# A change to a kernel

A Trainium2 kernel in raw Bass. Each change is traced through the code before it is run; then its result is given, and at the end why.

## The inputs

From the reference program:

~~~python
kernel_name = 'mk_macaron_d2_jaxref_r8_a4b6ee'
~~~

The reference program's inputs, by name, type and shape:

~~~text
L0_attn_x: float32 [8, 512, 128]
L0_attn_ema_out: float32 [128]
L0_attn_logit_decay: float32 []
L0_attn_log_tau: float32 []
L0_attn_log_blend: float32 []
L0_attn_logit_blend_seq: float32 []
L0_ffn_gate_w: float32 [128, 8]
L0_ffn_gate_b: float32 [8]
L0_ffn_w1: float32 [8, 128, 512]
L0_ffn_b1: float32 [8, 512]
L0_ffn_w2: float32 [8, 512, 128]
L0_ffn_b2: float32 [8, 128]
L1_attn_u: float32 [128]
L1_attn_W: float32 [384, 128]
L1_attn_b: float32 [384]
L1_attn_gamma: float32 [128]
L1_attn_beta: float32 [128]
L1_ffn_router_w: float32 [128, 8]
L1_ffn_w0_kernel: float32 [8, 128, 688]
L1_ffn_w1_kernel: float32 [8, 128, 688]
L1_ffn_wo_kernel: float32 [8, 688, 128]
~~~

## The kernel

This version passes the check below. Parts that the changes do not touch are left out, as marked.

~~~python
from contextlib import ExitStack
import concourse.bass as bass
from concourse import mybir
F32 = mybir.dt.float32
F16 = mybir.dt.float16
F32R = mybir.dt.float32r
BF16 = mybir.dt.bfloat16
I32 = mybir.dt.int32
U32 = mybir.dt.uint32
ALU = mybir.AluOpType
ACT = mybir.ActivationFunctionType
AX = mybir.AxisListType.X
P = 128
D = 128
B, T = 8, 512
NT = B * T // P
TPB = T // P
E = 8
LN_EPS = 1e-5
# ... lines 20 to 29 left out
CH = 128
NCH = T // CH
def flat(ap):
    return ap.rearrange("p a b -> p (a b)")
def after(eng, sem, value):
    if not (isinstance(value, int) and value <= 0):
        eng.wait_ge(sem, value)
def twice_each(eng, n, body):
    for u in range(2):
        body(0, u)
    with eng.Fori(1, n) as i:
        for u in range(2):
            body(i, u)
class Chain:
    def __init__(self, eng, sem):
        self.eng, self.sem, self.n = eng, sem, 0
    def __call__(self, instruction):
        self.n += 1
        instruction.then_inc(self.sem, 1)
        self.eng.wait_ge(self.sem, self.n)
class Stage:
    used = []
    def __init__(self, nc, ctx, name):
        self.nc, self.ctx, self.name = nc, ctx, name
    def sb(self, name, shape, dt=F32):
        return self.ctx.enter_context(self.nc.sbuf_tensor(f"{self.name}_{name}", shape, dt))
    def ps(self, name, shape, dt=F32):
        return self.ctx.enter_context(self.nc.psum_tensor(f"{self.name}_{name}", shape, dt))
    def sem(self, name):
        handle = self.nc.alloc_semaphore(f"{self.name}_{name}")
        Stage.used.append(handle)
        return handle
    def block(self):
        return self.ctx.enter_context(self.nc.Block())
def recycle(nc):
    nc.clear_and_free_semaphores(list(Stage.used))
    Stage.used.clear()
    nc.all_engine_barrier()
# ... lines 68 to 74 stand in the diff
        wrows = st.sb("wrows", [P, 3, D])
        scal = st.sb("scal", [P, 8])
        nscal = st.sb("nscal", [P, 8])
        ema = st.sb("ema", [P, 4])
        pt = st.ps("pt", [P, 512])
# ... lines 80 to 86 stand in the diff
        s_sum = st.sem("sum")
        s_act = st.sem("act")
        s_vec = st.sem("vec")
        block = st.block()
        LOADS = 16 * 12
        @block.sync
        def _(sp):
            sp.dma_start(k.X[:, :, :], dram.x.rearrange("b (j p) d -> p (b j) d", p=P)).then_inc(s_load, 16)
            sp.dma_start(k.GW0[:, :], dram.gate_w).then_inc(s_load, 16)
            sp.dma_start(k.RW1[:, :], dram.router_w).then_inc(s_load, 16)
            sp.dma_start(k.GB0[0:1, 0, :], dram.gate_b.rearrange("(a e) -> a e", a=1)).then_inc(s_load, 16)
            sp.dma_start(k.B2[0:1, :], dram.b2.rearrange("(a e) d -> a (e d)", a=1)).then_inc(s_load, 16)
            sp.dma_start(bcol[:, :], dram.b1.rearrange("e (c p) -> (e c) p", p=P)).then_inc(s_load, 16)
            sp.dma_start(wrows[:, :, :], dram.W.rearrange("(c p) d -> p c d", p=P)).then_inc(s_load, 16)
            with nc.allow_non_contiguous_dma("a few columns of one word"):
                sp.dma_start(ema[:, 0:1], dram.ema.rearrange("(p a) -> p a", a=1)).then_inc(s_load, 16)
                cols = k.COLS[:, :]
                sp.dma_start(cols[:, 0:1], dram.u.rearrange("(p a) -> p a", a=1)).then_inc(s_load, 16)
                sp.dma_start(cols[:, 1:2], dram.gamma.rearrange("(p a) -> p a", a=1)).then_inc(s_load, 16)
                sp.dma_start(cols[:, 2:3], dram.beta.rearrange("(p a) -> p a", a=1)).then_inc(s_load, 16)
                sp.dma_start(cols[:, 3:6], dram.b.rearrange("(c p) -> p c", p=P)).then_inc(s_load, 16)
            sp.wait_ge(s_zero, 1)
            rows = 16 * P
# ... lines 110 to 117 stand in the diff
                act.dma_start(scal[:, n:n + 1], name.rearrange("(a e) -> a e", a=1).to_broadcast([P, 1]))\
                   .then_inc(s_act, 16)
            act.wait_ge(s_act, 48)
            nc.scalar.activation(nscal[:, 0:1], scal[:, 0:1], ACT.Exp).then_inc(s_act, 1)
            nc.scalar.activation(nscal[:, 1:3], scal[:, 1:3], ACT.Exp, scale=-1.0).then_inc(s_act, 1)
            act.wait_ge(s_tr, 1)
            nc.scalar.copy(k.B1T[:, :], pt[:, 0:E * FC0]).then_inc(s_act, 1)
            nc.scalar.copy(k.WT[:, :], pt[:, P:P + 3 * P]).then_inc(s_act, 1)
            act.wait_ge(s_sum, 1)
            nc.scalar.activation(ema[:, 2:3], pe_[:, 0:1], ACT.Sqrt).then_inc(s_act, 1)
        @block.gpsimd
        def _(pool):
            nc.gpsimd.memset(k.IDENT[:, :], 1.0).then_inc(s_iota, 1)
            nc.gpsimd.memset(k.TRIU[:, :], 1.0).then_inc(s_iota, 1)
            nc.gpsimd.memset(k.ONESB[:, :], 1.0).then_inc(s_iota, 1)
# ... lines 133 to 138 stand in the diff
            nc.gpsimd.iota(ids[:, 1, :], pattern=[[0, NT]], base=0, channel_multiplier=1).then_inc(s_iota, 1)
# ... lines 140 to 146 stand in the diff
                                    base=0, pattern=[[1, P]], channel_multiplier=-1).then_inc(s_pool, 1)
            nc.gpsimd.affine_select(out=k.PAST[:, :], in_=k.PAST[:, :], compare_op=ALU.is_gt,
                                    fill=-4.0, base=0, pattern=[[-1, P]], channel_multiplier=1).then_inc(s_pool, 1)
            nc.gpsimd.memset(k.FIRST[0:1, 0:NT:TPB], 0.0).then_inc(s_pool, 1)
            nc.gpsimd.memset(k.RESET[:, 0:E * NT:NT], 0.0).then_inc(s_pool, 1)
        @block.vector
        def _(dve):
            link = Chain(dve, s_vec)
            nc.vector.memset(zeros[:, :], 0.0).then_inc(s_zero, 1)
# ... lines 156 to 173 left out
        def _(pe):
            pe.wait_ge(s_load, LOADS)
            pe.wait_ge(s_pool, 5)
            nc.tensor.transpose(pt[:, 0:E * FC0], bcol[:, :], k.IDENT[0:E * FC0, 0:E * FC0])
            for c in range(3):
                last = nc.tensor.transpose(pt[:, P + c * P:P + (c + 1) * P], wrows[:, c, :], k.IDENT[:, :])
# ... lines 180 to 295 stand in the diff
    link(nc.vector.tensor_reduce(w.m[:, :], L, AX, ALU.max))
    link(nc.vector.tensor_tensor(w.p[:, :, :], L, over(w.m[:, :]), ALU.subtract))
    dve.wait_ge(s_exp, 1)
    link(nc.vector.tensor_reduce(w.m[:, :], w.q[:, :, :], AX, ALU.add))
    link(nc.vector.reciprocal(w.r[:, :], w.m[:, :]))
# ... lines 301 to 309 left out
class Work:
    def __init__(self, st):
        self.p, self.q, self.s = (st.sb(n, [P, NT, E]) for n in "pqs")
        self.m, self.r, self.a, self.b, self.c, self.g = (st.sb("v" + n, [P, NT]) for n in "mrabcg")
def route0(nc, name, k):
    with ExitStack() as ctx:
        st = Stage(nc, ctx, name)
# ... lines 317 to 320 left out
        NB = 4
# ... lines 322 to 326 left out
        s_vec = st.sem("vec")
# ... lines 328 to 330 left out
        s_use = st.sem("use")
        block = st.block()
        @block.scalar
        def _(act):
            act.wait_ge(s_vec, 2)
            nc.scalar.activation(w.q[:, :, :], w.p[:, :, :], ACT.Exp).then_inc(s_exp, 1)
# ... lines 337 to 383 left out
def experts0(nc, name, k, dram, delta):
    with ExitStack() as ctx:
        st = Stage(nc, ctx, name)
# ... lines 387 to 397 left out
        s_tr = st.sem("tr")
        s_xt = st.sem("xt")
# ... lines 400 to 404 left out
        block = st.block()
        @block.sync
        def _(sp):
            def load(i, u):
                e = 2 * i + u
                after(sp, s_dn, e - 1)
                sp.dma_start(w1[u][:, :], dram.w1[bass.ds(e, 1), :, :].rearrange("a d f -> (a d) f"))\
                  .then_inc(s_w[u], 16)
                sp.dma_start(w2[u][:, :, :], dram.w2[bass.ds(e, 1), :, :].rearrange("a (c p) d -> p (a c) d", p=P))\
                  .then_inc(s_w[u], 16)
            twice_each(sp, E // 2, load)
# ... lines 416 to 425 stand in the diff
                                             out_offset=bass.IndirectOffsetOnAxis(ap=k.SLOT_ROW[0:CAP0, 1, e:e + 1],
                                                                                  axis=0),
                                             in_=eo[0:CAP0, e, :], in_offset=None, bounds_check=NT * P - 1,
                                             oob_is_err=False).then_inc(s_sca, 16)
        @block.tensor
        def _(pe):
            pe.wait_ge(s_gat, 16 * E)
            for e in range(E):
                last = nc.tensor.transpose(psX[:, e // 4, (e % 4) * CAP0:(e % 4 + 1) * CAP0], xe[0:CAP0, e, :],
# ... lines 435 to 437 left out
            def expert(i, u):
                e = 2 * i + u
                pe.wait_ge(s_w[u], 32 * (i + 1))
                for c in range(FC0):
                    last = nc.tensor.matmul(psA[u][:, c * CAP0:(c + 1) * CAP0], w1[u][:, c * P:(c + 1) * P],
# ... lines 443 to 448 left out
                for c in range(FC0):
                    last = nc.tensor.matmul(psB[u][0:CAP0, 0:D], hid[u][:, c, :], w2[u][:, c, :],
# ... lines 451 to 454 left out
        def _(act):
            def gelu(i, u):
                e = 2 * i + u
                after(act, s_dn, e - 1)
                act.wait_ge(s_up, e + 1)
                for c in range(FC0):
                    nc.scalar.activation(hid[u][:, c, :], psA[u][:, c * CAP0:(c + 1) * CAP0], ACT.Gelu_apprx_tanh,
                                         bias=k.B1T[:, bass.ds(e * FC0 + c, 1)]).then_inc(s_hid, 1)
            twice_each(act, E // 2, gelu)
        @block.vector
        def _(dve):
            dve.wait_ge(s_tr, 1)
            for h in range(2):
                nc.vector.tensor_copy(xet[:, h * 4 * CAP0:(h + 1) * 4 * CAP0], psX[:, h, 0:4 * CAP0]).then_inc(s_xt, 1)
            def evacuate(i, u):
                e = 2 * i + u
                dve.wait_ge(s_dn, e + 1)
                nc.vector.tensor_copy(eo[0:CAP0, bass.ds(e, 1), :].rearrange("p a d -> p (a d)"),
                                      psB[u][0:CAP0, 0:D]).then_inc(s_eo, 1)
            twice_each(dve, E // 2, evacuate)
# ... lines 475 to 485 stand in the diff
        seq = st.sb("seq", [P, NT])
        fam = st.sb("fam", [P, NT])
        em = st.sb("em", [P, NT])
        att = st.sb("att", [P, NT])
# ... lines 490 to 612 stand in the diff
        w = Work(st)
# ... lines 614 to 623 left out
        NB = 4
# ... lines 625 to 627 left out
        psM = st.ps("psM", [P, 512])
        s_hot = st.sem("hot")
        s_use = st.sem("use")
        psC = st.ps("psC", [P, 2, NT * E])
        psN = st.ps("psN", [P, 512])
        s_vec = st.sem("vec")
        s_exp = st.sem("exp")
# ... lines 635 to 640 stand in the diff
            nc.scalar.activation(w.q[:, :, :], w.p[:, :, :], ACT.Exp).then_inc(s_exp, 1)
        @block.vector
        def _(dve):
            link = Chain(dve, s_vec)
# ... lines 645 to 718 left out
def experts1(nc, name, k, dram, delta):
    with ExitStack() as ctx:
        st = Stage(nc, ctx, name)
# ... lines 722 to 744 left out
        s_tr = st.sem("tr")
# ... lines 746 to 757 left out
        block = st.block()
# ... lines 759 to 771 left out
        def _(sp):
# ... lines 773 to 787 left out
        def _(pool):
            def gather(n):
                e, h = n // 2, n % 2
                if n >= 2:
                    pool.wait_ge(s_tr, n - 1)
                for g in range(HALF):
                    col = (h * HALF + g) * E + e
                    nc.gpsimd.indirect_dma_start(
                        out=xe[h][:, g, :], out_offset=None, in_=dram.normed[:, :],
                        in_offset=bass.IndirectOffsetOnAxis(ap=k.SRC_ROW[:, col:col + 1], axis=0))\
                      .then_inc(s_xe[h], 16)
            def scatter(n):
# ... lines 800 to 802 left out
                for g in range(HALF):
                    col = (h * HALF + g) * E + e
                    pool.wait_ge(s_eo, HALF * n + g + 1)
                    nc.gpsimd.indirect_dma_start(
# ... lines 807 to 817 stand in the diff
        @block.tensor
        def _(pe):
            def turn(n, e, h):
                pe.wait_ge(s_xe[h], 16 * HALF * (e + 1))
                after(pe, s_xl, n)
                for g in range(HALF):
                    last = nc.tensor.transpose(psX[:, g * CAP1:(g + 1) * CAP1], xe[h][:, g, :], k.IDENT[:, :])
                last.then_inc(s_tr, 1)
# ... lines 826 to 836 left out
            def turn_back(n):
                pe.wait_ge(s_et, n + 1)
                after(pe, s_eo, HALF * n)
                for g in range(HALF):
                    last = nc.tensor.transpose(psO[:, g * P:(g + 1) * P], eot[:, g * CAP1:(g + 1) * CAP1],
                                               k.IDENT[:, :])
                last.then_inc(s_op, 1)
            def unit(n, e, u, h, last):
# ... lines 845 to 958 left out
def attention1(nc, name, k):
    with ExitStack() as ctx:
        st = Stage(nc, ctx, name)
# ... lines 962 to 965 left out
        S = [st.sb(f"S{u}", [P, CH + 1, B, 3]) for u in range(2)]
        HB = B // 2
# ... lines 968 to 975 left out
        s_tr = st.sem("tr")
        s_x = st.sem("x")
        block = st.block()
        XT = k.XT[:, :].rearrange("p (b t) -> p b t", b=B)
        STEPS = CH + 1
# ... lines 981 to 1048 left out
        def _(dve):
# ... lines 1050 to 1076 left out
            dve.wait_ge(s_tr, NCH)
            for b in range(B):
                add_piece(NCH - 1, b)
def store(nc, k, out, left):
    with ExitStack() as ctx:
        st = Stage(nc, ctx, "store")
        s_out = st.sem("out")
        fold = Fold(nc, st, k, *left) if left is not None else None
        block = st.block()
# ... lines 1086 to 1104 stand in the diff
            u, W, b, gamma, beta, router_w, w0k, w1k, wok, out):
    dram = Names()
    dram.x, dram.ema, dram.log_tau, dram.log_blend, dram.logit_blend_seq = x, ema, log_tau, log_blend, logit_blend_seq
    dram.gate_w, dram.gate_b, dram.w1, dram.b1, dram.w2, dram.b2 = gate_w, gate_b, w1, b1, w2, b2
    dram.u, dram.W, dram.b, dram.gamma, dram.beta = u, W, b, gamma, beta
    dram.router_w, dram.w0k, dram.w1k, dram.wok = router_w, w0k, w1k, wok
    dram.normed = nc.dram_tensor("normed", (B * T, D), F32).ap()
    dram.delta0 = [nc.dram_tensor(f"delta{n}", (B * T, D), F32).ap() for n in range(2)]
    dram.delta1 = [nc.dram_tensor(f"delta_b{n}", (B * T, D), F32).ap() for n in range(2)]
    with ExitStack() as ctx:
# ... lines 1115 to 1125 stand in the diff
        k.ONES = st.sb("ONES", [P, P])
        k.IDENTB = st.sb("IDENTB", [P, P], BF16)
        k.PAST = st.sb("PAST", [P, P], BF16)
        k.FIRST = st.sb("FIRST", [P, NT])
# ... lines 1130 to 1133 left out
        k.GW0 = st.sb("GW0", [P, E])
        k.RW1 = st.sb("RW1", [P, E])
        k.GB0 = st.sb("GB0", [1, NT, E])
# ... lines 1137 to 1139 left out
        k.COLS = st.sb("COLS", [P, 8])
        k.SCAL = st.sb("SCAL", [P, 8])
        k.EMA = st.sb("EMA", [P, 2])
        k.GATE0 = st.sb("GATE0", [P, NT])
        k.SLOT_ROW = st.sb("SLOT_ROW", [P, 2, E], U32)
        k.SRC_ROW = st.sb("SRC_ROW", [P, B * E], U32)
        k.DST_ROW = st.sb("DST_ROW", [P, B * E], U32)
# ... lines 1147 to 1180 stand in the diff
        'L1_attn_u', 'L1_attn_W', 'L1_attn_b', 'L1_attn_gamma', 'L1_attn_beta',
        'L1_ffn_router_w', 'L1_ffn_w0_kernel', 'L1_ffn_w1_kernel', 'L1_ffn_wo_kernel']
_OUT = (B, T, D)
# ... lines 1184 to 1198 left out
~~~

## The check

Each version is built for the chip and then run in the instruction-level simulator with its race detector on. The run must end, and the outputs must be finite and agree with the reference within bounds. A version can fail by a data race, a semaphore race, a deadlock, NaN or inf, wrong values, a read of memory that it has not written, or a refusal by the build. The simulator fills memory that was never written with NaN and refuses most reads of bytes that still belong to an earlier tile. The race detector takes semaphore waits and drains, with what follows from them, as order. Queue order serves between TensorE's matmuls and transposes, except in the row-tile case below; on another engine it does not order a compute instruction's write after an earlier compute instruction's read, whatever the distance. It also counts as data races, when nothing orders them, two engines on one PSUM bank and 32-partition quadrant, reads included; two matmuls from different row tiles of one tiling mode into one bank and quadrant; and two Pool instructions in which different Q7 cores both read or both write the same 16 partitions, the cores being counted from each operand's start partition. A wait on an engine's compute instruction covers its earlier compute instructions. Most reads of SBUF or PSUM bytes last written under another tensor's name are refused, padding included.

## Change 1, to the kernel above

~~~diff
--- before.py
+++ after.py
@@ -68,7 +68,7 @@
 def setup(nc, k, dram):
     with ExitStack() as ctx:
         st = Stage(nc, ctx, "set")
-        zeros = st.sb("zeros", [P, 16 * D])
+        zeros = k.ZEROS
         iota = st.sb("iota", [P, E * CAP1], I32)
         ids = st.sb("ids", [P, 3, NT], I32)
         bcol = st.sb("bcol", [E * FC0, P])
@@ -80,7 +80,7 @@
         pe_ = st.ps("pe", [P, 512])
         s_load = st.sem("load")
         s_zero = st.sem("zero")
-        s_zdma = st.sem("zdma")
+        k.s_zeroed = st.sem("zeroed")
         s_pool = st.sem("pool")
         s_iota = st.sem("iota")
         s_tr = st.sem("tr")
@@ -110,8 +110,7 @@
             for y in dram.delta0 + dram.delta1:
                 for n in range(NT // 16):
                     sp.dma_start(y[n * rows:(n + 1) * rows, :].rearrange("(p a) d -> p (a d)", p=P),
-                                 zeros[:, :]).then_inc(s_zdma, 16)
-            sp.wait_ge(s_zdma, 16 * 4 * (NT // 16))
+                                 zeros[:, :]).then_inc(k.s_zeroed, 16)
         @block.scalar
         def _(act):
             for n, name in enumerate((dram.log_tau, dram.log_blend, dram.logit_blend_seq)):
@@ -133,6 +132,7 @@
             nc.gpsimd.memset(k.ONES[:, :], 1.0).then_inc(s_iota, 1)
             nc.gpsimd.memset(k.PAST[:, :], 0.0).then_inc(s_iota, 1)
             nc.gpsimd.memset(k.FIRST[:, :], -4.0).then_inc(s_iota, 1)
+            nc.gpsimd.memset(k.COLS[:, 6:7], LN_EPS).then_inc(s_iota, 1)
             nc.gpsimd.memset(k.RESET[:, :], 1.0).then_inc(s_iota, 1)
             nc.gpsimd.iota(iota[:, :], pattern=[[1, E * CAP1]], base=0, channel_multiplier=0).then_inc(s_iota, 1)
             nc.gpsimd.iota(ids[:, 0, :], pattern=[[1, NT]], base=0, channel_multiplier=0).then_inc(s_iota, 1)
@@ -140,7 +140,7 @@
             nc.gpsimd.iota(ids[:, 2, :], pattern=[[0, NT]], base=1, channel_multiplier=0).then_inc(s_iota, 1)
             for e in range(E):
                 nc.gpsimd.memset(k.RANK[:, e:e + 1], float(E - e)).then_inc(s_iota, 1)
-            pool.wait_ge(s_iota, 11 + E)
+            pool.wait_ge(s_iota, 12 + E)
             nc.gpsimd.affine_select(out=k.IDENT[:, :], in_=k.IDENT[:, :], compare_op=ALU.is_equal, fill=0.0,
                                     base=0, pattern=[[-1, P]], channel_multiplier=1).then_inc(s_pool, 1)
             nc.gpsimd.affine_select(out=k.TRIU[:, :], in_=k.TRIU[:, :], compare_op=ALU.is_ge, fill=0.0,
@@ -180,116 +180,169 @@
             last.then_inc(s_tr, 1)
             pe.wait_ge(s_vec, 3)
             nc.tensor.matmul(pe_[:, 0:1], k.ONES[:, :], ema[:, 1:2], start=True, stop=True).then_inc(s_sum, 1)
-def statistics(nc, dve, link, k, s_bn, fold=None):
-    for t in range(NT):
-        if fold is not None:
-            fold(t)
-        nc.vector.bn_stats(k.BN[:, t, :], k.X[:, t, :]).then_inc(s_bn, 1)
-    dve.wait_ge(s_bn, NT)
-    link(nc.vector.tensor_tensor(k.ST[:, 0, :], k.BN[:, :, 1], k.BN[:, :, 4], ALU.add))
-    link(nc.vector.tensor_tensor(k.ST[:, 1, :], k.BN[:, :, 1], k.BN[:, :, 4], ALU.subtract))
-    link(nc.vector.tensor_tensor(k.ST[:, 2, :], k.BN[:, :, 2], k.BN[:, :, 5], ALU.add))
-    link(nc.vector.tensor_scalar(k.MEAN[:, :], k.ST[:, 0, :], 0.5, None, ALU.mult))
-    link(nc.vector.tensor_tensor(k.ST[:, 0, :], k.ST[:, 1, :], k.ST[:, 1, :], ALU.mult))
-    link(nc.vector.tensor_scalar(k.ST[:, 2, :], k.ST[:, 2, :], 1.0 / D, LN_EPS, ALU.mult, ALU.add))
-    link(nc.vector.scalar_tensor_tensor(out=k.VARE[:, :], in0=k.ST[:, 0, :], scalar=0.25, in1=k.ST[:, 2, :],
-                                        op0=ALU.mult, op1=ALU.add))
+GROUPS = [slice(g * 8, (g + 1) * 8) for g in range(NT // 8)]
+QUADS = 2
+def tiles_of(group):
+    return list(range(NT))[group]
 class Fold:
-    def __init__(self, nc, st, k, delta, gate):
-        self.nc, self.k, self.delta, self.gate = nc, k, delta, gate
+    def __init__(self, nc, st, k, delta, gate, groups=GROUPS):
+        self.nc, self.k, self.delta, self.gate, self.groups = nc, k, delta, gate, groups
         self.y = st.sb("y", [P, NT, D])
-        self.s_y = [st.sem(f"y{q}") for q in range(4)]
+        self.s_y = [st.sem(f"y{g}") for g in range(len(groups))]
         self.s_f = st.sem("f")
     def load(self, sp):
-        n = NT // 4
-        for q in range(4):
-            sp.dma_start(self.y[:, q * n:(q + 1) * n, :],
-                         self.delta[q * n * P:(q + 1) * n * P, :].rearrange("(t p) d -> p t d", p=P))\
-              .then_inc(self.s_y[q], 16)
-    def add(self, dve, t, wait):
+        for g, group in enumerate(self.groups):
+            sp.dma_start(self.y[:, group, :], self.delta.rearrange("(t p) d -> p t d", p=P)[:, group, :])\
+              .then_inc(self.s_y[g], 16)
+    def add(self, dve, g):
+        nc, k, group = self.nc, self.k, self.groups[g]
+        dve.wait_ge(self.s_y[g], 16)
+        if self.gate is None:
+            for q in range(QUADS):
+                quad = slice(group.start + 4 * q * (group.step or 1), group.start + (4 * q + 3) * (group.step or 1) + 1,
+                             group.step)
+                nc.vector.tensor_tensor(k.X[:, quad, :], k.X[:, quad, :], self.y[:, quad, :], ALU.add)\
+                  .then_inc(self.s_f, 4)
+        else:
+            for t in tiles_of(group):
+                nc.vector.scalar_tensor_tensor(out=k.X[:, t, :], in0=self.y[:, t, :], scalar=self.gate[:, t:t + 1],
+                                               in1=k.X[:, t, :], op0=ALU.mult, op1=ALU.add).then_inc(self.s_f, 1)
+class Norm:
+    def __init__(self, nc, st, k, xn, groups=GROUPS, fold=None):
+        self.nc, self.k, self.xn, self.groups, self.fold = nc, k, xn, groups, fold
+        self.s_bn = st.sem("bn")
+        self.s_mv = st.sem("mv")
+        self.s_std = st.sem("std")
+        self.s_rs = st.sem("rs")
+        self.s_nb = st.sem("nb")
+        self.s_xv = st.sem("xv")
+        self.s_xa = st.sem("xa")
+    MV = 7
+    def vector(self, dve):
         nc, k = self.nc, self.k
-        if t % (NT // 4) == 0:
-            dve.wait_ge(self.s_y[t // (NT // 4)], 16)
-        if self.gate is not None:
-            nc.vector.scalar_tensor_tensor(out=k.X[:, t, :], in0=self.y[:, t, :], scalar=self.gate[:, t:t + 1],
-                                           in1=k.X[:, t, :], op0=ALU.mult, op1=ALU.add).then_inc(self.s_f, 1)
-        elif t % TPB == 0:
-            nc.vector.tensor_tensor(k.X[:, t:t + TPB, :], k.X[:, t:t + TPB, :], self.y[:, t:t + TPB, :], ALU.add)\
-              .then_inc(self.s_f, TPB)
-        if wait:
-            dve.wait_ge(self.s_f, t + 1 if self.gate is not None else t - t % TPB + TPB)
-def normalize(nc, name, k, delta=None, gate=None, weights=None, rows=None, keep_t=None, bias=None):
+        for g in range(len(self.groups) + 1):
+            if g < len(self.groups):
+                if self.fold is not None:
+                    self.fold.add(dve, g)
+                for n, t in enumerate(tiles_of(self.groups[g])):
+                    if self.fold is not None and (self.fold.gate is not None or n % 4 == 0):
+                        dve.wait_ge(self.fold.s_f, 8 * g + n + (1 if self.fold.gate is not None else 4))
+                    nc.vector.bn_stats(k.BN[:, t, :], k.X[:, t, :]).then_inc(self.s_bn, 1)
+            if g >= 1:
+                group = self.groups[g - 1]
+                dve.wait_ge(self.s_std, g)
+                nc.vector.reciprocal(k.RSTD[:, group], k.STD[:, group]).then_inc(self.s_rs, 1)
+                dve.wait_ge(self.s_rs, g)
+                for t in tiles_of(group)[0::2]:
+                    nc.vector.tensor_scalar(self.xn[:, t, :], k.X[:, t, :], k.MEAN[:, t:t + 1], k.RSTD[:, t:t + 1],
+                                            ALU.subtract, ALU.mult).then_inc(self.s_xv, 1)
+    def gpsimd(self, pool):
+        nc, k, tt = self.nc, self.k, self.nc.gpsimd.tensor_tensor
+        for g, group in enumerate(self.groups):
+            mean_e, var_e, mean_o, var_o = (k.BN[:, group, i] for i in (1, 2, 4, 5))
+            dif, var, both = k.DIF[:, group], k.VAR[:, group], k.BOTH[:, group]
+            n = self.MV * g
+            pool.wait_ge(self.s_bn, 8 * (g + 1))
+            tt(dif, mean_e, mean_o, ALU.subtract).then_inc(self.s_mv, 1)
+            tt(var, var_e, var_o, ALU.add).then_inc(self.s_mv, 1)
+            tt(both, mean_e, mean_o, ALU.add).then_inc(self.s_mv, 1)
+            pool.wait_ge(self.s_mv, n + 3)
+            tt(dif, dif, dif, ALU.mult).then_inc(self.s_mv, 1)
+            nc.gpsimd.tensor_scalar(k.MEAN[:, group], both, 0.5, None, ALU.mult).then_inc(self.s_mv, 1)
+            pool.wait_ge(self.s_mv, n + 5)
+            nc.gpsimd.tensor_scalar(dif, dif, D / 4.0, None, ALU.mult).then_inc(self.s_mv, 1)
+            pool.wait_ge(self.s_mv, n + 6)
+            tt(var, var, dif, ALU.add).then_inc(self.s_mv, 1)
+            nc.gpsimd.tensor_scalar(both, k.MEAN[:, group], -1.0, None, ALU.mult).then_inc(self.s_nb, 1)
+            pool.wait_ge(self.s_nb, 2 * g + 1)
+            pool.wait_ge(self.s_rs, g + 1)
+            tt(k.NBIAS[:, group], both, k.RSTD[:, group], ALU.mult).then_inc(self.s_nb, 1)
+    def root(self, act, g):
+        group = self.groups[g]
+        act.wait_ge(self.s_mv, self.MV * (g + 1))
+        self.nc.scalar.activation(self.k.STD[:, group], self.k.VAR[:, group], ACT.Sqrt, scale=1.0 / D,
+                                  bias=self.k.COLS[:, 6:7]).then_inc(self.s_std, 1)
+    def odd_tiles(self, act, g):
+        k = self.k
+        act.wait_ge(self.s_nb, 2 * (g + 1))
+        for t in tiles_of(self.groups[g])[1::2]:
+            self.nc.scalar.activation(self.xn[:, t, :], k.X[:, t, :], ACT.Identity, scale=k.RSTD[:, t:t + 1],
+                                      bias=k.NBIAS[:, t:t + 1]).then_inc(self.s_xa, 1)
+    def wait_quad(self, eng, q):
+        eng.wait_ge(self.s_xv, 2 * (q + 1))
+        eng.wait_ge(self.s_xa, 2 * (q + 1))
+def normalize(nc, name, k, delta=None, gate=None, weights=None, rows=None, keep_t=None, bias=None, groups=GROUPS):
     with ExitStack() as ctx:
         st = Stage(nc, ctx, name)
-        xn = st.sb("xn", [P, NT, D])
+        xn = k.xn
         xts = [st.sb(f"xts{u}", [P, T]) for u in range(2)]
         psT = [st.ps(f"psT{u}", [P, T]) for u in range(3)]
-        s_vec = st.sem("vec")
-        s_bn = st.sem("bn")
-        s_std = st.sem("std")
-        s_xn = st.sem("xn")
-        s_store = st.sem("store")
         s_tr = st.sem("tr")
         s_xt = st.sem("xt")
         s_lg = st.sem("lg")
-        fold = Fold(nc, st, k, delta, gate) if delta is not None else None
+        fold = Fold(nc, st, k, delta, gate, groups) if delta is not None else None
+        norm = Norm(nc, st, k, xn, groups, fold)
+        QUADS_ALL = QUADS * len(groups)
+        quads = [tiles_of(g)[4 * q:4 * q + 4] for g in groups for q in range(QUADS)]
         block = st.block()
         @block.vector
         def _(dve):
-            link = Chain(dve, s_vec)
-            statistics(nc, dve, link, k, s_bn, None if fold is None else lambda t: fold.add(dve, t, True))
-            dve.wait_ge(s_std, 1)
-            link(nc.vector.reciprocal(k.RSTD[:, :], k.ST[:, 0, :]))
-            for t in range(NT):
-                nc.vector.tensor_scalar(xn[:, t, :], k.X[:, t, :], k.MEAN[:, t:t + 1], k.RSTD[:, t:t + 1],
-                                        ALU.subtract, ALU.mult).then_inc(s_xn, 1)
+            norm.vector(dve)
+        @block.gpsimd
+        def _(pool):
+            norm.gpsimd(pool)
         @block.scalar
         def _(act):
-            act.wait_ge(s_vec, 7)
-            nc.scalar.activation(k.ST[:, 0, :], k.VARE[:, :], ACT.Sqrt).then_inc(s_std, 1)
-            for b in range(B):
-                if keep_t is None and b >= 2:
-                    act.wait_ge(s_lg, b - 1)
-                act.wait_ge(s_tr, b + 1)
+            def copy(q):
+                if keep_t is None and q >= 2:
+                    act.wait_ge(s_lg, q - 1)
+                act.wait_ge(s_tr, q + 1)
                 if keep_t is None:
-                    nc.scalar.copy(xts[b % 2][:, :], psT[b % 3][:, :]).then_inc(s_xt, 1)
+                    nc.scalar.copy(xts[q % 2][:, :], psT[q % 3][:, :]).then_inc(s_xt, 1)
                 else:
-                    nc.scalar.activation(keep_t[:, b * T:(b + 1) * T], psT[b % 3][:, :], ACT.Identity,
-                                         bias=k.COLS[:, 2:3], scale=k.COLS[:, 1:2]).then_inc(s_xt, 1)
+                    b, ch = quads[q][0] // TPB, quads[q][0] % TPB
+                    nc.scalar.activation(
+                        keep_t[:, :].rearrange("p (b t) -> p b t", b=B)[:, b:b + 4, ch * P:(ch + 1) * P],
+                        psT[q % 3][:, :].rearrange("p (b t) -> p b t", b=4), ACT.Identity,
+                        bias=k.COLS[:, 2:3], scale=k.COLS[:, 1:2]).then_inc(s_xt, 1)
+            norm.root(act, 0)
+            for g in range(len(groups)):
+                norm.odd_tiles(act, g)
+                if g + 1 < len(groups):
+                    norm.root(act, g + 1)
+                for q in range(QUADS * g, QUADS * (g + 1)):
+                    copy(q)
         @block.sync
         def _(sp):
             if fold is not None:
                 fold.load(sp)
             if rows is not None:
-                for b in range(B):
-                    sp.wait_ge(s_xn, TPB * (b + 1))
-                    sp.dma_start(rows[b * T:(b + 1) * T, :].rearrange("(j p) d -> p j d", p=P),
-                                 xn[:, b * TPB:(b + 1) * TPB, :]).then_inc(s_store, 16)
-                sp.wait_ge(s_store, 16 * B)
+                for q in range(QUADS_ALL):
+                    norm.wait_quad(sp, q)
+                    sp.dma_start(rows[q * T:(q + 1) * T, :].rearrange("(j p) d -> p j d", p=P),
+                                 xn[:, q * TPB:(q + 1) * TPB, :]).then_inc(k.s_rows, 16)
         @block.tensor
         def _(pe):
             if bias is not None:
                 nc.tensor.matmul(k.psL[:, 0:NT * E], k.ONES[0:1, :], bias, start=True, stop=False,
                                  skip_group_check=True)
-            def logits(b):
-                pe.wait_ge(s_xt, b + 1)
-                for j in range(TPB):
-                    t = b * TPB + j
-                    last = nc.tensor.matmul(k.psL[:, t * E:(t + 1) * E], xts[b % 2][:, j * P:(j + 1) * P],
+            def logits(q):
+                pe.wait_ge(s_xt, q + 1)
+                for j, t in enumerate(quads[q]):
+                    last = nc.tensor.matmul(k.psL[:, t * E:(t + 1) * E], xts[q % 2][:, j * P:(j + 1) * P],
                                             weights, start=bias is None, stop=True, skip_group_check=True)
                 last.then_inc(s_lg, 1)
-            for b in range(B):
-                pe.wait_ge(s_xn, TPB * (b + 1))
-                if b >= 3:
-                    pe.wait_ge(s_xt, b - 2)
-                for j in range(TPB):
-                    last = nc.tensor.transpose(psT[b % 3][:, j * P:(j + 1) * P], xn[:, b * TPB + j, :],
-                                               k.IDENT[:, :])
+            for q in range(QUADS_ALL):
+                norm.wait_quad(pe, q)
+                if q >= 3:
+                    pe.wait_ge(s_xt, q - 2)
+                for j, t in enumerate(quads[q]):
+                    last = nc.tensor.transpose(psT[q % 3][:, j * P:(j + 1) * P], xn[:, t, :], k.IDENT[:, :])
                 last.then_inc(s_tr, 1)
-                if weights is not None and b >= 1:
-                    logits(b - 1)
+                if weights is not None and q >= 1:
+                    logits(q - 1)
             if weights is not None:
-                logits(B - 1)
+                logits(QUADS_ALL - 1)
 def softmax_over_experts(nc, dve, link, k, w, s_exp):
     L = k.psL[:, 0:NT * E].rearrange("p (t e) -> p t e", e=E)
     over = lambda v: v.unsqueeze(2).to_broadcast([P, NT, E])
@@ -416,10 +469,12 @@
             sp.wait_ge(s_sca, 16 * E)
         @block.gpsimd
         def _(pool):
+            pool.wait_ge(k.s_rows, 16 * B)
             for e in range(E):
                 nc.gpsimd.indirect_dma_start(out=xe[0:CAP0, e, :], out_offset=None, in_=dram.normed[:, :],
                                              in_offset=bass.IndirectOffsetOnAxis(ap=k.SLOT_ROW[0:CAP0, 0, e:e + 1],
                                                                                  axis=0)).then_inc(s_gat, 16)
+            pool.wait_ge(k.s_zeroed, 16 * 4 * (NT // 16))
             for e in range(E):
                 pool.wait_ge(s_eo, e + 1)
                 nc.gpsimd.indirect_dma_start(out=delta[:, :],
@@ -475,11 +530,10 @@
 def attention0(nc, name, k, delta, gate):
     with ExitStack() as ctx:
         st = Stage(nc, ctx, name)
-        xns = [st.sb(f"xns{u}", [P, TPB, D]) for u in range(2)]
-        gos = [st.sb(f"gos{u}", [P, TPB, D]) for u in range(2)]
-        sq = st.sb("sq", [P, TPB, D])
+        xn = st.sb("xn", [P, NT, D])
         go = st.sb("go", [P, NT, D])
-        ons = [st.sb(f"ons{u}", [P, TPB, D]) for u in range(2)]
+        on = st.sb("on", [P, NT, D])
+        sq = st.sb("sq", [P, 2, D])
         ont = [st.sb(f"ont{u}", [P, T]) for u in range(2)]
         ss = st.sb("ss", [P, NT])
         rn = st.sb("rn", [P, NT])
@@ -490,123 +544,164 @@
         psT = [st.ps(f"psT{u}", [P, T]) for u in range(2)]
         psM = [st.ps(f"psM{j}", [P, T]) for j in range(TPB)]
         psE = st.ps("psE", [P, 512])
-        s_vec = st.sem("vec")
-        s_std = st.sem("std")
-        s_xn = st.sem("xn")
         s_go = st.sem("go")
-        s_sq = st.sem("sq")
         s_ss = st.sem("ss")
-        s_cp = st.sem("cp")
         s_nrm = st.sem("nrm")
+        s_rn = st.sem("rn")
         s_on = st.sem("on")
         s_tr = st.sem("tr")
         s_ot = st.sem("ot")
         s_sim = st.sem("sim")
         s_max = st.sem("max")
+        s_vec = st.sem("vec")
         s_nov = st.sem("nov")
         s_x = st.sem("x")
-        s_bn = st.sem("bn")
+        STEPS = 5
+        PARTS = [range(0, 2), range(2, B)]
+        cols = [slice(p[0] * TPB, (p[-1] + 1) * TPB) for p in PARTS]
+        halves = [slice(h * NT // 2, (h + 1) * NT // 2) for h in range(2)]
         fold = Fold(nc, st, k, delta, gate)
+        norm = Norm(nc, st, k, xn, GROUPS, fold)
         block = st.block()
         @block.sync
         def _(sp):
             fold.load(sp)
+        @block.gpsimd
+        def _(pool):
+            norm.gpsimd(pool)
         @block.vector
         def _(dve):
+            norm.vector(dve)
+            def inverse(n):
+                dve.wait_ge(s_nrm, n + 1)
+                nc.vector.tensor_scalar(rn[:, cols[n]], rn[:, cols[n]], 1e-12, None, ALU.max).then_inc(s_rn, 1)
+                dve.wait_ge(s_rn, 2 * n + 1)
+                nc.vector.reciprocal(rn[:, cols[n]], rn[:, cols[n]]).then_inc(s_rn, 1)
+            def largest(b):
+                for t in range(b * TPB, (b + 1) * TPB):
+                    dve.wait_ge(s_sim, t + 1)
+                    nc.vector.tensor_reduce(seq[:, t:t + 1], psM[t % TPB][:, 0:(t % TPB + 1) * P], AX, ALU.max)\
+                      .then_inc(s_max, 1)
             link = Chain(dve, s_vec)
-            statistics(nc, dve, link, k, s_bn, lambda t: fold.add(dve, t, True))
-            dve.wait_ge(s_std, 1)
-            link(nc.vector.reciprocal(k.RSTD[:, :], k.ST[:, 0, :]))
-            def norm(i, u):
-                b = 2 * i + u
-                after(dve, s_go, b - 1)
-                for j in range(TPB):
-                    t = b * TPB + j
-                    nc.vector.tensor_scalar(xns[u][:, j, :], k.X[:, t, :], k.MEAN[:, bass.ds(t, 1)],
-                                            k.RSTD[:, bass.ds(t, 1)], ALU.subtract, ALU.mult).then_inc(s_xn, 1)
-                dve.wait_ge(s_go, b + 1)
-                after(dve, s_ss, b)
-                nc.vector.tensor_tensor(sq[:, :, :], gos[u][:, :, :], gos[u][:, :, :], ALU.mult).then_inc(s_sq, 1)
-                dve.wait_ge(s_sq, b + 1)
-                nc.vector.tensor_reduce(ss[:, bass.ds(b * TPB, TPB)], sq[:, :, :], AX, ALU.add).then_inc(s_ss, 1)
-            twice_each(dve, B // 2, norm)
-            dve.wait_ge(s_nrm, 1)
-            link(nc.vector.tensor_scalar(rn[:, :], rn[:, :], 1e-12, None, ALU.max))
-            link(nc.vector.reciprocal(rn[:, :], rn[:, :]))
-            dve.wait_ge(s_cp, B)
-            def similar(i, u):
-                b = 2 * i + u
-                after(dve, s_tr, b - 1)
-                for j in range(TPB):
-                    t = b * TPB + j
-                    nc.vector.tensor_scalar(ons[u][:, j, :], go[:, t, :], rn[:, bass.ds(t, 1)], None,
-                                            ALU.mult).then_inc(s_on, 1)
-                for j in range(TPB):
-                    dve.wait_ge(s_sim, b * TPB + j + 1)
-                    nc.vector.tensor_reduce(seq[:, bass.ds(b * TPB + j, 1)], psM[j][:, 0:(j + 1) * P], AX, ALU.max)\
-                      .then_inc(s_max, 1)
-            twice_each(dve, B // 2, similar)
-            dve.wait_ge(s_max, NT)
-            link(nc.vector.tensor_copy(em[:, :], psE[:, 0:NT]))
-            link(nc.vector.tensor_tensor(fam[:, :], em[:, :], k.FIRST[:, :], ALU.add))
-            link(nc.vector.tensor_tensor(seq[:, :], seq[:, :], fam[:, :], ALU.max))
-            link(nc.vector.tensor_scalar(fam[:, :], em[:, :], k.SCAL[:, 4:5], None, ALU.mult))
-            link(nc.vector.scalar_tensor_tensor(out=fam[:, :], in0=seq[:, :], scalar=k.SCAL[:, 2:3], in1=fam[:, :],
-                                                op0=ALU.mult, op1=ALU.add))
-            dve.wait_ge(s_nov, 1)
-            link(nc.vector.tensor_scalar(att[:, :], att[:, :], k.SCAL[:, 1:2], k.SCAL[:, 3:4], ALU.mult, ALU.add))
-            with dve.Fori(0, NT // 8) as i:
-                for u in range(8):
-                    t = i * 8 + u
-                    nc.vector.scalar_tensor_tensor(out=k.X[:, t, :], in0=go[:, t, :], scalar=att[:, bass.ds(t, 1)],
-                                                   in1=k.X[:, t, :], op0=ALU.mult, op1=ALU.add).then_inc(s_x, 1)
+            def familiar(h):
+                c = halves[h]
+                dve.wait_ge(s_max, NT // 2 * (h + 1))
+                link(nc.vector.tensor_tensor(fam[:, c], psE[:, c], k.FIRST[:, c], ALU.add))
+                link(nc.vector.tensor_tensor(seq[:, c], seq[:, c], fam[:, c], ALU.max))
+                link(nc.vector.tensor_scalar(em[:, c], psE[:, c], k.SCAL[:, 4:5], None, ALU.mult))
+                link(nc.vector.scalar_tensor_tensor(out=fam[:, c], in0=seq[:, c], scalar=k.SCAL[:, 2:3],
+                                                    in1=em[:, c], op0=ALU.mult, op1=ALU.add))
+            def attended(h):
+                c = halves[h]
+                dve.wait_ge(s_nov, h + 1)
+                link(nc.vector.tensor_scalar(att[:, c], att[:, c], k.SCAL[:, 1:2], k.SCAL[:, 3:4], ALU.mult, ALU.add))
+            def add(t):
+                nc.vector.scalar_tensor_tensor(out=k.X[:, t, :], in0=go[:, t, :], scalar=att[:, t:t + 1],
+                                               in1=k.X[:, t, :], op0=ALU.mult, op1=ALU.add).then_inc(s_x, 1)
+            inverse(0)
+            largest(0)
+            inverse(1)
+            for b in range(1, B):
+                largest(b)
+                if b == B // 2 - 1:
+                    familiar(0)
+                if b == B // 2:
+                    attended(0)
+                if b >= B // 2 and b < B - 1:
+                    for t in range((b - B // 2) * 6, min((b - B // 2 + 1) * 6, NT // 2)):
+                        add(t)
+            familiar(1)
+            attended(1)
+            for t in range(NT // 2, NT):
+                add(t)
         @block.scalar
         def _(act):
-            act.wait_ge(s_vec, 7)
-            nc.scalar.activation(k.ST[:, 0, :], k.VARE[:, :], ACT.Sqrt).then_inc(s_std, 1)
-            def gelu(i, u):
-                b = 2 * i + u
-                after(act, s_cp, b - 1)
-                after(act, s_sq, b - 1)
-                act.wait_ge(s_xn, TPB * (b + 1))
-                nc.scalar.activation(gos[u][:, :, :], xns[u][:, :, :], ACT.Gelu_apprx_tanh).then_inc(s_go, 1)
-            twice_each(act, B // 2, gelu)
-            act.wait_ge(s_ss, B)
-            nc.scalar.activation(rn[:, :], ss[:, :], ACT.Sqrt).then_inc(s_nrm, 1)
-            def turned(i, u):
-                b = 2 * i + u
-                after(act, s_sim, (b - 1) * TPB)
+            def gelu(b):
+                norm.wait_quad(act, b)
+                nc.scalar.activation(go[:, b * TPB:(b + 1) * TPB, :], xn[:, b * TPB:(b + 1) * TPB, :],
+                                     ACT.Gelu_apprx_tanh).then_inc(s_go, 1)
+            def length(b):
+                act.wait_ge(s_go, b + 1)
+                for t in range(b * TPB, (b + 1) * TPB):
+                    if t >= 2:
+                        act.wait_ge(s_ss, t - 1)
+                    nc.scalar.activation(sq[:, t % 2, :], go[:, t, :], ACT.Square, accum_out=ss[:, t:t + 1])\
+                      .then_inc(s_ss, 1)
+            def root(n):
+                act.wait_ge(s_ss, cols[n].stop)
+                nc.scalar.activation(rn[:, cols[n]], ss[:, cols[n]], ACT.Sqrt).then_inc(s_nrm, 1)
+            def unit(b):
+                for t in range(b * TPB, (b + 1) * TPB):
+                    nc.scalar.activation(on[:, t, :], go[:, t, :], ACT.Identity, scale=rn[:, t:t + 1])\
+                      .then_inc(s_on, 1)
+            def turned(b):
+                if b >= 2:
+                    act.wait_ge(s_sim, (b - 1) * TPB)
                 act.wait_ge(s_tr, b + 1)
-                nc.scalar.copy(ont[u][:, :], psT[u][:, :]).then_inc(s_ot, 1)
-            twice_each(act, B // 2, turned)
-            act.wait_ge(s_vec, 15)
-            nc.scalar.activation(att[:, :], fam[:, :], ACT.Exp, scale=k.SCAL[:, 0:1]).then_inc(s_nov, 1)
-        @block.gpsimd
-        def _(pool):
-            def copy(i, u):
-                b = 2 * i + u
-                pool.wait_ge(s_go, b + 1)
-                nc.gpsimd.tensor_copy(go[:, bass.ds(b * TPB, TPB), :], gos[u][:, :, :]).then_inc(s_cp, 1)
-            twice_each(pool, B // 2, copy)
+                nc.scalar.copy(ont[b % 2][:, :], psT[b % 2][:, :]).then_inc(s_ot, 1)
+            norm.root(act, 0)
+            for g in range(len(GROUPS)):
+                norm.odd_tiles(act, g)
+                if g + 1 < len(GROUPS):
+                    norm.root(act, g + 1)
+            gelu(0)
+            gelu(1)
+            length(0)
+            length(1)
+            root(0)
+            gelu(2)
+            act.wait_ge(s_rn, 2)
+            unit(0)
+            gelu(3)
+            unit(1)
+            turned(0)
+            length(2)
+            length(3)
+            for b in range(4, B):
+                gelu(b)
+                if b == 5:
+                    turned(1)
+                if b >= 5:
+                    length(b - 1)
+            length(B - 1)
+            root(1)
+            act.wait_ge(s_rn, 4)
+            for b in range(2, B + 1):
+                if b < B:
+                    unit(b)
+                if b >= 3:
+                    turned(b - 1)
+                if b == 6:
+                    act.wait_ge(s_vec, STEPS - 1)
+                    nc.scalar.activation(att[:, halves[0]], fam[:, halves[0]], ACT.Exp, scale=k.SCAL[:, 0:1])\
+                      .then_inc(s_nov, 1)
+            act.wait_ge(s_vec, 2 * STEPS - 1)
+            nc.scalar.activation(att[:, halves[1]], fam[:, halves[1]], ACT.Exp, scale=k.SCAL[:, 0:1])\
+              .then_inc(s_nov, 1)
         @block.tensor
         def _(pe):
-            def batch(i, u):
-                b = 2 * i + u
+            def turn(b):
                 pe.wait_ge(s_on, TPB * (b + 1))
-                after(pe, s_ot, b - 1)
+                if b >= 2:
+                    pe.wait_ge(s_ot, b - 1)
                 for j in range(TPB):
-                    last = nc.tensor.transpose(psT[u][:, j * P:(j + 1) * P], ons[u][:, j, :], k.IDENT[:, :])
+                    last = nc.tensor.transpose(psT[b % 2][:, j * P:(j + 1) * P], on[:, b * TPB + j, :],
+                                               k.IDENT[:, :])
                 last.then_inc(s_tr, 1)
+            turn(0)
+            for b in range(B):
+                if b + 1 < B:
+                    turn(b + 1)
                 pe.wait_ge(s_ot, b + 1)
                 for j in range(TPB):
-                    n = (j + 1) * P
-                    after(pe, s_max, (b - 1) * TPB + j + 1)
-                    mine = ont[u][:, j * P:(j + 1) * P]
-                    nc.tensor.matmul(psM[j][:, 0:n], mine, ont[u][:, 0:n], start=True, stop=False)
+                    t, n = b * TPB + j, (j + 1) * P
+                    if b >= 1:
+                        pe.wait_ge(s_max, t - TPB + 1)
+                    mine = ont[b % 2][:, j * P:(j + 1) * P]
+                    nc.tensor.matmul(psM[j][:, 0:n], mine, ont[b % 2][:, 0:n], start=True, stop=False)
                     nc.tensor.matmul(psM[j][:, n - P:n], k.IDENTB[:, :], k.PAST[:, :], start=False, stop=True)
-                    nc.tensor.matmul(psE[:, bass.ds(b * TPB + j, 1)], mine, k.EMA[:, 0:1], start=True, stop=True,
+                    nc.tensor.matmul(psE[:, t:t + 1], mine, k.EMA[:, 0:1], start=True, stop=True,
                                      skip_group_check=True).then_inc(s_sim, 1)
-            twice_each(pe, B // 2, batch)
 def route1(nc, name, k):
     with ExitStack() as ctx:
         st = Stage(nc, ctx, name)
@@ -635,6 +730,9 @@
         s_cnt = st.sem("cnt")
         block = st.block()
         over = lambda v: v.unsqueeze(2).to_broadcast([P, NT, E])
+        @block.sync
+        def _(sp):
+            sp.wait_ge(k.s_rows, 16 * B)
         @block.scalar
         def _(act):
             act.wait_ge(s_vec, 2)
@@ -807,11 +905,13 @@
                         out=delta[:, :], out_offset=bass.IndirectOffsetOnAxis(ap=k.DST_ROW[:, col:col + 1], axis=0),
                         in_=eo[h][:, g, :], in_offset=None, bounds_check=B * T - 1, oob_is_err=False,
                         compute_op=ALU.add).then_inc(s_sc[h], 16)
-            gather(0)
-            gather(1)
+            AHEAD = 4
+            pool.wait_ge(k.s_rows, 16 * B)
+            for n in range(AHEAD):
+                gather(n)
             for n in range(2 * E):
-                if n + 2 < 2 * E:
-                    gather(n + 2)
+                if n + AHEAD < 2 * E:
+                    gather(n + AHEAD)
                 scatter(n)
             for h in range(2):
                 pool.wait_ge(s_sc[h], 16 * HALF * E)
@@ -1086,19 +1186,18 @@
         @block.vector
         def _(dve):
             if fold is not None:
-                for t in range(NT):
-                    fold.add(dve, t, False)
+                for g in range(len(GROUPS)):
+                    fold.add(dve, g)
         @block.sync
         def _(sp):
             if fold is not None:
                 fold.load(sp)
-            n = NT // 4
             o = out.rearrange("b (j p) d -> p (b j) d", p=P)
-            for q in range(4):
+            for g, group in enumerate(GROUPS):
                 if fold is not None:
-                    sp.wait_ge(fold.s_f, n * (q + 1))
-                sp.dma_start(o[:, n * q:n * (q + 1), :], k.X[:, n * q:n * (q + 1), :]).then_inc(s_out, 16)
-            sp.wait_ge(s_out, 64)
+                    sp.wait_ge(fold.s_f, 8 * (g + 1))
+                sp.dma_start(o[:, group, :], k.X[:, group, :]).then_inc(s_out, 16)
+            sp.wait_ge(s_out, 16 * len(GROUPS))
 class Names:
     pass
 def macaron(nc, x, ema, log_tau, log_blend, logit_blend_seq, gate_w, gate_b, w1, b1, w2, b2,
@@ -1115,11 +1214,10 @@
         st = Stage(nc, ctx, "k")
         k = Names()
         k.X = st.sb("X", [P, NT, D])
+        k.ZEROS = st.sb("ZEROS", [P, 16 * D])
         k.BN = st.sb("BN", [P, NT, 6])
-        k.ST = st.sb("ST", [P, 3, NT])
-        k.MEAN = st.sb("MEAN", [P, NT])
-        k.VARE = st.sb("VARE", [P, NT])
-        k.RSTD = st.sb("RSTD", [P, NT])
+        k.MEAN, k.DIF, k.VAR, k.BOTH, k.STD, k.RSTD, k.NBIAS = (
+            st.sb(n, [P, NT]) for n in ("MEAN", "DIF", "VAR", "BOTH", "STD", "RSTD", "NBIAS"))
         k.IDENT = st.sb("IDENT", [P, P])
         k.TRIU = st.sb("TRIU", [P, P], BF16)
         k.ONESB = st.sb("ONESB", [P, P], BF16)
@@ -1147,34 +1245,44 @@
         k.SGATE = st.sb("SGATE", [P, B * E])
         def ffn0(n, **kw):
             with ExitStack() as own:
-                k.psL = Stage(nc, own, f"f0{n}").ps("psL", [P, 512])
-                normalize(nc, f"n0{n}", k, weights=k.GW0[:, :], rows=dram.normed, bias=flat(k.GB0[0:1, :, :]), **kw)
-                route0(nc, f"r0{n}", k)
-            experts0(nc, f"e0{n}", k, dram, dram.delta0[n])
+                held = Stage(nc, own, f"f0{n}")
+                k.s_rows = held.sem("rows")
+                with ExitStack() as routing:
+                    k.psL = Stage(nc, routing, f"l0{n}").ps("psL", [P, 512])
+                    k.xn = held.sb("xn", [P, NT, D])
+                    normalize(nc, f"n0{n}", k, weights=k.GW0[:, :], rows=dram.normed,
+                              bias=flat(k.GB0[0:1, :, :]), **kw)
+                    route0(nc, f"r0{n}", k)
+                experts0(nc, f"e0{n}", k, dram, dram.delta0[n])
         def ffn1(n, **kw):
             with ExitStack() as own:
-                k.psL = Stage(nc, own, f"f1{n}").ps("psL", [P, 512])
-                normalize(nc, f"n1{n}", k, weights=k.RW1[:, :], rows=dram.normed, **kw)
-                route1(nc, f"r1{n}", k)
-            experts1(nc, f"e1{n}", k, dram, dram.delta1[n])
+                held = Stage(nc, own, f"f1{n}")
+                k.s_rows = held.sem("rows")
+                with ExitStack() as routing:
+                    k.psL = Stage(nc, routing, f"l1{n}").ps("psL", [P, 512])
+                    k.xn = Stage(nc, routing, f"x1{n}").sb("xn", [P, NT, D])
+                    normalize(nc, f"n1{n}", k, weights=k.RW1[:, :], rows=dram.normed, **kw)
+                    route1(nc, f"r1{n}", k)
+                experts1(nc, f"e1{n}", k, dram, dram.delta1[n])
         def attn1(**kw):
             with ExitStack() as own:
-                k.XT = Stage(nc, own, "t1").sb("XT", [P, B * T])
-                normalize(nc, "n2", k, keep_t=k.XT, **kw)
+                held = Stage(nc, own, "t1")
+                k.XT = held.sb("XT", [P, B * T])
+                k.xn = held.sb("xn", [P, NT, D])
+                normalize(nc, "n2", k, keep_t=k.XT, groups=[slice(ch, NT, TPB) for ch in range(TPB)], **kw)
                 attention1(nc, "a1", k)
         d0, d1, g0 = dram.delta0, dram.delta1, k.GATE0
         stages = [
             lambda: ffn0(0), lambda: attention0(nc, "a0", k, d0[0], g0), lambda: ffn0(1),
             lambda: ffn1(0, delta=d0[1], gate=g0), lambda: attn1(delta=d1[0]), lambda: ffn1(1),
         ]
-        left = [(d0[0], g0), None, (d0[1], g0), (d1[0], None), None, (d1[1], None)]
         Stage.used.clear()
         setup(nc, k, dram)
         for n, s in enumerate(stages[:STAGES]):
             if n in (3, 5):
                 recycle(nc)
             s()
-        store(nc, k, out, left[STAGES - 1])
+        store(nc, k, out, [(d0[0], g0), None, (d0[1], g0), (d1[0], None), None, (d1[1], None)][STAGES - 1])
 STAGES = 6
 _INS = ['L0_attn_x', 'L0_attn_ema_out', 'L0_attn_log_tau', 'L0_attn_log_blend', 'L0_attn_logit_blend_seq',
         'L0_ffn_gate_w', 'L0_ffn_gate_b', 'L0_ffn_w1', 'L0_ffn_b1', 'L0_ffn_w2', 'L0_ffn_b2',
~~~

### Trace

1. Hunks in order.
 - setup: `zeros` becomes `k.ZEROS`. `s_zdma` becomes `k.s_zeroed`, and its wait goes. A Pool memset of `COLS[:, 6:7]` is added, and the count becomes `12 + E`.
 - `statistics` goes; `Fold` works by groups; `Norm` splits the work over DVE, Pool and ACT through `s_bn, s_mv, s_std, s_rs, s_nb, s_xv, s_xa`.
 - `normalize`: quads, `k.xn`, row stores counted on `k.s_rows`.
 - experts0: Pool waits on `k.s_rows` and `k.s_zeroed`.
 - attention0: rewritten with `go`, `on`, `sq`, `psT`, `psM`, `psE`, in two halves.
 - route1: SP waits on `s_rows`. experts1: `AHEAD = 4`. store: groups of 8 tiles.
 - macaron: new names, with scopes for `psL` and `xn`.

2. setup. Pool instructions on `s_iota`: eight memsets (IDENT, TRIU, ONESB, ONES, PAST, FIRST, COLS, RESET), one `iota`, three `ids`, E of RANK, so 12 + E, as waited. COLS column 6 is disjoint from the DMAs into columns 0 to 5. `k.ZEROS` is filled under that name before `sp.wait_ge(s_zero, 1)`. Its DMAs number 4 × 2 = 8, so 128 increments; experts0 waits for 16·4·2 = 128 before its first scatter. ZEROS lives as long as `k`. DVE lines 156 to 173 are left out, so any wait there on `s_iota` cannot be checked.

3. `Norm`, g = 0. DVE runs 8 `bn_stats`, then goes to group 1's before waiting `s_std >= 1`. Pool waits `s_bn >= 8`; it makes three results, waits 3, squares `dif` and writes MEAN (5), scales `dif` after 5, adds into `var` after 6, reaching 7. ACT `root(0)` waits 7. The reciprocal gives `s_rs = 1`, which releases NBIAS on Pool and then `odd_tiles(0)` at `s_nb >= 2`. Could DVE and Pool hold each other? Pool's wait `s_rs >= g + 1` needs from Pool only what `s_std` needs, and that comes from sums Pool has already made. At g = 3 DVE takes the extra trip g = 4 and waits `s_std >= 4`; that is reached with `s_mv = 28`. No cycle.

4. Does DVE read MEAN too early? ACT's `s_mv >= 7(g+1)` covers MEAN, and DVE waits on `s_std`, so that chain orders it. Is `both` overwritten under a reader? The MEAN instruction that reads it is inside `s_mv >= n + 5`. STD's bias is column 6, now written.

5. Quads. Tiles 0 and 2 come from DVE, 1 and 3 from ACT: `wait_quad(0)` asks 2 and 2. For q = 7 it asks 16 and 16, the totals. With strided groups, group ch = 1 holds tiles 1, 5, 9, ...; its second `Fold` quad is slice(17, 30, 4), four tiles; `s_f` rises by 4, matching `8 * g + n + 4` at n = 0 and 4. In `keep_t` the quad starting at tile 17 gives b = 4, ch = 1, which places its four blocks correctly.

6. Row stores. Eight DMAs give 128 = 16·B. In ffn0 `k.xn` belongs to `held` and outlives experts0, whose Pool waits for all 128 before gathering. In ffn1 `xn` is freed after route1, and SP in route1 waits for 128 first. `normed` is therefore whole before any gather.

7. experts1. `gather(2)` waits `s_tr >= 1` and `gather(3)` waits `s_tr >= 2`, so `xe[h]` is read before refill. In the loop, `gather(n+4)` waits on transpose n+2 before `scatter(n)`. Does PE need scatter n earlier? The order of PE's units is left out; the printed waits show no cycle, and nothing more can be claimed.

8. attention0, lengths and counts. `sq[:, t % 2]` is reused after `s_ss >= t - 1`, so t − 2 is complete. `root(0)` waits 8, `root(1)` waits 32. `inverse(0)` takes `s_rn` to 2, `inverse(1)` to 4, as ACT waits. DVE's links number 4 (familiar 0), 5 (attended 0), 9, 10; ACT waits 4 and 9. No stall: `largest(0)` needs `s_sim` 4, which needs `turned(0)`, issued before ACT's `root(1)`; and `s_nov` 1 comes after `turned(5)`, which needs `s_sim` 16 only.

9. The removed DVE wait in attention0: formerly `dve.wait_ge(s_max, NT)` stood before the only read of `psE`, so all 32 EMA matmuls were over. Now `familiar(0)` runs at b = 3, after `dve.wait_ge(s_max, NT // 2 * (h + 1))`, which is 16. It reads `psE[:, c]` with c = 0:16 twice: in the first `tensor_tensor` and in the `tensor_scalar` into `em`.

10. Can PE be writing `psE` then? At b = 4 it issues `nc.tensor.matmul(psE[:, t:t + 1], ...)` for t = 16 to 19. Its waits are `turn(5)`'s `s_on >= 24` (from ACT's `unit(5)`) and `s_ot >= 4`, then `s_ot >= 5` (from ACT's `turned(4)`, which waits `s_sim >= 12` and `s_tr >= 5`) and `s_max >= t - 3`, that is 13, 14, 15, 16. `s_max` reaches 16 with the last reduction of `largest(3)`, before the first instruction of `familiar(0)`. So none of these waits covers either DVE read. The first that would is t = 20 with `s_max >= 17`, since `largest(4)` follows `familiar(0)`.

11. Do the disjoint columns save it? `psE` is [P, 512] fp32, 2 KiB, one bank, and both sides use all 128 partitions. The Trainium skill's PSUM page says a PE write and a VectorE read on the same bank and quadrant collide even at different addresses, and the check counts that as a data race. Is there an order the other way, DVE waiting for t = 19? `familiar(0)` waits only for the first 16 reductions. ACT's `s_vec >= 4` wait is at its b = 6, after `turned(4)` at b = 5, so it does not hold back PE's t = 16 to 19 either. Nothing orders the pair.

12. The rest. `familiar(1)` waits 32, when PE has finished, so it is clean. DVE's `add(t)` writes X after ACT's odd-tile reads, through `s_nrm`. PSUM in attention0 is 2 + 4 + 1 = 7 banks. store: thresholds 8, 16, 24, 32 match `s_f`, with `s_out` 64.

13. Weighing: setup and the first ffn0 trace clean on the printed lines. The fault met first is in attention0: DVE's reads of `psE` for the first half against PE's EMA matmuls for tiles 16 to 19 in the same bank. No wait separates them on any schedule, so a data race report is forecast.

Verdict before the run: it fails with a data race (chance of passing: 4 in 100).

### Result

The version failed with a data race.

~~~text
PsumBankConflict: PSUM bank conflict (core 0): DVE READ(a0_psE) and the earlier PE WRITE(a0_psE) both use PSUM bank 6, partitions 0-31, and nothing orders them: the earlier instruction is PE instruction #489 and engine DVE is only synchronized with PE instructions through #476.
Prior Instruction I-1915 :  PE Matmult out=[dt.float32@a0_psE_set+18:[[512, 128], [1, 1]]] in=[dt.float32@k_EMA_set:[[2, 128], [1, 1]], dt.float32@a0_ont0_set+256:[[512, 128], [1, 128]]] start_tensor_calc=True stop_tensor_calc=True tile_size=(128, 128) tile_position=(0, 0)  update:S[a0_sim]++1
Current Instruction I-1528 : DVE TensorTensor wait:S[a0_max]>=16 out=[dt.float32@a0_fam_set:[[32, 128], [1, 16]]] in=[dt.float32@a0_psE_set:[[512, 128], [1, 16]], dt.float32@k_FIRST_set:[[32, 128], [1, 16]]] op=AluOpType.add  update:S[a0_vec]++1
~~~

## Trying a fix

Steps 9 to 11 found this fault. The current DVE TensorTensor, waiting `a0_max` >= 16, is `familiar(0)`'s first read of `a0_psE`; the earlier PE instruction #489 is an EMA matmul into bank 6, while DVE is synchronized only through #476. A repair can separate the halves: one bank for each keeps the overlap.

~~~diff
--- before.py
+++ after.py
@@ -544,5 +544,5 @@
         psT = [st.ps(f"psT{u}", [P, T]) for u in range(2)]
         psM = [st.ps(f"psM{j}", [P, T]) for j in range(TPB)]
-        psE = st.ps("psE", [P, 512])
+        psE = [st.ps(f"psE{h}", [P, 512]) for h in range(2)]
         s_go = st.sem("go")
         s_ss = st.sem("ss")
@@ -587,7 +587,7 @@
                 c = halves[h]
                 dve.wait_ge(s_max, NT // 2 * (h + 1))
-                link(nc.vector.tensor_tensor(fam[:, c], psE[:, c], k.FIRST[:, c], ALU.add))
+                link(nc.vector.tensor_tensor(fam[:, c], psE[h][:, c], k.FIRST[:, c], ALU.add))
                 link(nc.vector.tensor_tensor(seq[:, c], seq[:, c], fam[:, c], ALU.max))
-                link(nc.vector.tensor_scalar(em[:, c], psE[:, c], k.SCAL[:, 4:5], None, ALU.mult))
+                link(nc.vector.tensor_scalar(em[:, c], psE[h][:, c], k.SCAL[:, 4:5], None, ALU.mult))
                 link(nc.vector.scalar_tensor_tensor(out=fam[:, c], in0=seq[:, c], scalar=k.SCAL[:, 2:3],
                                                     in1=em[:, c], op0=ALU.mult, op1=ALU.add))
@@ -701,5 +701,5 @@
                     nc.tensor.matmul(psM[j][:, 0:n], mine, ont[b % 2][:, 0:n], start=True, stop=False)
                     nc.tensor.matmul(psM[j][:, n - P:n], k.IDENTB[:, :], k.PAST[:, :], start=False, stop=True)
-                    nc.tensor.matmul(psE[:, t:t + 1], mine, k.EMA[:, 0:1], start=True, stop=True,
+                    nc.tensor.matmul(psE[b // (B // 2)][:, t:t + 1], mine, k.EMA[:, 0:1], start=True, stop=True,
                                      skip_group_check=True).then_inc(s_sim, 1)
 def route1(nc, name, k):
~~~

Tiles 0 to 15 now go to the first bank, whose last write is covered by `s_max` 16 through `s_sim` 16; tiles 16 to 31 go to the second, read after `s_max` 32. Both reads in each half are mended. The new risk is space: 2 + 4 + 2 = 8 banks, the whole PSUM, with `psL` already released. No count changes. A later fault in the partly left-out `experts1` or setup could still show. Chance of passing: 86 in 100.

The patched version passed the check.

The patch cures the fault, in the simulator (not run on a chip). Tiles 0 to 15 and 16 to 31 now write different banks, so `familiar(0)` may still overlap PE's later matmuls. It gives up the eighth PSUM bank in attention0 and adds no wait. Another place to mend would be PE: before its first `psE` write at b = 4 it could wait `s_vec` 3, holding those matmuls back. The other hunks were not tested alone.

## Why change 1 failed

The check's rule, which the Trainium skill's PSUM page also gives, goes by bank and 32-partition quadrant, not by address: disjoint columns of one bank do not separate a PE write from a VectorE read. Before the change, `dve.wait_ge(s_max, NT)` stood before the one read of `psE`, when every write was over.

A chip would be harmed if the accesses overlap: that page measures `PSUM_COLLISION` with wrong data for such pairs.

The trace in hindsight. The forecast was right. Steps 9 to 11 decided it, and they hold.

Step 8 is false in a detail: `turned(5)` "needs `s_sim` 16 only". It also runs `act.wait_ge(s_tr, b + 1)`, so `s_tr` 6. The conclusion of no stall stands, since `turn(5)` opens PE's b = 4 trip, before any matmul of that trip.

Steps 2 and 7 left doubts on unprinted lines (waits on `s_iota`, PE's unit order). The patched version keeps that code and passed, so the check settles them for the simulator.

To carry over. When a wait for all tiles is cut to a wait for half so that reading can start earlier, check whether the other engine still writes later columns of the same PSUM bank and quadrant; disjoint columns do not separate the accesses; separate banks or quadrants do, and so does a wait that orders the two.
